# A change to a kernel

A Trainium2 kernel in raw Bass. Each change is traced through the code before it is run; then its result is given, and at the end why.

## The inputs

From the reference program:

~~~python
kernel_name = 'mk_seq_postln_d1_jaxref_r4_94e149'
~~~

The reference program's inputs, by name, type and shape:

~~~text
L0_attn_x: float32 [16, 1024, 256]
L0_attn_qW: float32 [4, 64, 64]
L0_attn_qb: float32 [4, 64]
L0_attn_kW: float32 [4, 64, 64]
L0_attn_kb: float32 [4, 64]
L0_attn_vW: float32 [4, 64, 64]
L0_attn_vb: float32 [4, 64]
L0_attn_oW: float32 [4, 64, 64]
L0_attn_ob: float32 [4, 64]
L0_attn_J: float32 [256]
L0_ffn_router_w: float32 [16, 256]
L0_ffn_correction_bias: float32 [16]
L0_ffn_gate_w: float32 [16, 256, 64]
L0_ffn_up_w: float32 [16, 256, 64]
L0_ffn_down_w: float32 [16, 64, 256]
L0_ffn_shared_gate_w: float32 [512, 256]
L0_ffn_shared_up_w: float32 [512, 256]
L0_ffn_shared_down_w: float32 [256, 512]
~~~

## The kernel

This version passes the check below. Parts that the changes do not touch are left out, as marked.

~~~python
from contextlib import ExitStack
import concourse.bass as bass
import numpy as np
from concourse import mybir
ALU = mybir.AluOpType
ACT = mybir.ActivationFunctionType
F32 = mybir.dt.float32
F16 = mybir.dt.float16
BF16 = mybir.dt.bfloat16
AX = mybir.AxisListType.X
P = 128
B, T, D = 16, 1024, 256
HEADS, DH, COMP = 16, 16, 64
NHG = 4
ST = T // P
QS = 256.0
SIGN = {(1, 0): -1.0, (2, 0): -1.0, (3, 0): -1.0, (2, 1): -1.0, (3, 2): -1.0, (1, 3): -1.0}
NTOK = B * T
TB = 512
NTB = NTOK // TB
SUB = TB // P
E, EH, HS = 16, 64, 512
# ... lines 23 to 25 left out
XS = 256.0
RSQRT = ("x", "half", "y0", "u1", "v1", "y1", "u2", "v2", "y2", "u3", "v3", "y3")
def rsqrt(dve, V, S, rnd, last, y, x, u, eps, scale):
    def step(ins):
        ins.then_inc(S.sem, 1)
    I32 = mybir.dt.int32
    S.wait(dve, rnd, last)
    step(V.tensor_scalar(u, x, eps, scale, ALU.add, ALU.mult))
    S.wait(dve, rnd, "x")
    step(V.tensor_scalar(y.bitcast(I32), u.bitcast(I32), 1, None, ALU.logical_shift_right))
    S.wait(dve, rnd, "half")
    step(V.tensor_scalar(y.bitcast(I32), y.bitcast(I32), -1.0, float(0x5f3759df), ALU.mult, ALU.add))
    for n in (1, 2, 3):
        S.wait(dve, rnd, f"y{n - 1}")
        step(V.tensor_tensor(x, y, y, ALU.mult))
        S.wait(dve, rnd, f"u{n}")
        step(V.scalar_tensor_tensor(out=x, in0=x, scalar=-0.5, in1=u, op0=ALU.mult, op1=ALU.mult))
        S.wait(dve, rnd, f"v{n}")
        step(V.scalar_tensor_tensor(out=y, in0=x, scalar=1.5, in1=y, op0=ALU.add, op1=ALU.mult))
class Steps:
    def __init__(self, sem, names):
        self.sem, self.at, self.n = sem, {s: i + 1 for i, s in enumerate(names)}, len(names)
    def wait(self, eng, rnd, step):
        eng.wait_ge(self.sem, rnd * self.n + self.at[step])
# ... lines 50 to 56 left out
def attention(nc, x, qW, qb, kW, kb, vW, vb, oW, ob, J, x1):
    xrows = x.rearrange("b t d -> (b t) d")
    with ExitStack() as ctx:
        def sb(name, shape, dt=F32):
            return ctx.enter_context(nc.sbuf_tensor(name, shape, dt))
        def sem(name):
            return ctx.enter_context(nc.semaphore(name))
        qk = sb("qk", [P, 2, 2, HEADS // 2, T], F16)
        vall = sb("v_all", [P, 2, ST, D])
        vstat = sb("v_stat", [P, ST, 4, 2, DH])
        prob = sb("prob", [P, 8, T])
        osb = sb("osb", [P, T])
        onorm = sb("o_norm", [P, T])
        rden = sb("rden", [P, 2, 16])
# ... lines 71 to 78 stand in the diff
        qkn = sb("qkn", [P, 2, 4, COMP])
        n2 = sb("n2", [P, 2, COMP])
# ... lines 81 to 87 stand in the diff
        bqkv = sb("bqkv", [P, 3, D])
        bo = sb("bo", [P, D])
        id32 = sb("id32", [P, P])
        jt = sb("jt", [P, 4])
        st6 = sb("st6", [P, ST, 6])
        mv = sb("mv", [P, ST, 2])
        rstd = sb("rstd", [P, ST])
        ru = sb("ru", [P, ST])
        spare = sb("spare", [P, 1])
        pspare = sb("pspare", [P, ST])
        base = prob[:, 0:3, :].rearrange("p a b -> p (a b)")
        wbase = base[:, 0:768].rearrange("p (m w o) -> p m w o", m=3, w=4)
        wobase = base[:, 768:1024].rearrange("p (w o) -> p w o", w=4)
        bbase = base[:, 1024:2048].rearrange("p (m w o) -> p m w o", m=4, w=4)
# ... lines 102 to 112 stand in the diff
        pool_setup = sem("pool_setup")
        dve_setup = sem("dve_setup")
        act_setup = sem("act_setup")
        w_max = sem("w_max")
        x_loaded = sem("x_loaded")
        y_loaded = sem("y_loaded")
        y_biased = sem("y_biased")
        x1_stored = sem("x1_stored")
        scores_done = sem("scores_done")
        exp_done = sem("exp_done")
        pv_done = sem("pv_done")
        v_staged = sem("v_staged")
# ... lines 125 to 131 stand in the diff
        PE_QK = Steps(sem("pe_qk"), ["q", "k"])
        PE_V = Steps(sem("pe_v"), ["v"])
        DV_QKV = Steps(sem("dve_qkv"), ["qk", "sq", "n2a", "n2", *RSQRT, "norm", "qhi", "khi", "qlo", "klo", "qdup", "kdup"])
        DV_V = Steps(sem("dve_v"), ["v"])
        DV_LN = Steps(sem("dve_ln"), [f"stats{s}" for s in range(ST)] + [f"mean{s}" for s in range(ST)] + [*RSQRT]
                      + [f"out{s}" for s in range(ST)])
        DV_NORM = Steps(sem("dve_norm"), ["o0", "o1", "r0", "m0", "r1", "m1"])
        DV_OT = Steps(sem("dve_ot"), ["n0", "n1"])
        NW = 6 + 4
        block = ctx.enter_context(nc.Block())
        def each_iteration(eng, prologue, body, tail, batch_end=lambda b, par: None):
            def batch(b, par, edge):
                for hg in range(NHG):
                    body(b * 4 + hg, hg, b, par, edge)
                batch_end(b, par)
            prologue()
            batch(0, 0, "first")
# ... lines 149 to 151 left out
            batch(B - 3, 1, "")
            batch(B - 2, 0, "last but one")
            batch(B - 1, 1, "last")
            tail()
        def products(hg, b, edge):
            if edge == "first" and hg < 2:
                return None, None
# ... lines 159 to 167 stand in the diff
            def load_x(w):
                if not (isinstance(w, int) and w == 0):
                    PL_X.wait(sp, w - 1, "lo")
                sp.dma_start(xt[:], xrows[bass.ds(w * 2 * P, 2 * P), :].rearrange("(k p) d -> p k d", p=P)).then_inc(x_loaded, 16)
            def turn_x(w, k):
# ... lines 173 to 182 stand in the diff
                sp.dma_start_transpose(qk[:, par, :, :, s * P:s * P + P].rearrange("p m a t -> p (m a) t"),
                                       parts[:, k].rearrange("p m h s d -> p (m h s d)")).then_inc(turned[k], 16)
            def prologue():
                load_x(0)
                for m, v in enumerate((qb, kb, vb, ob)):
                    sp.dma_start(bbase[:, m], v.partition_broadcast(P)).then_inc(w_loaded, 16)
                for j in range(4):
                    for second in range(2):
                        r = 32 * j + DH * second
                        sp.dma_start(wobase[r:r + DH], oW[:, DH * j:DH * j + DH].rearrange("w d o -> d w o")).then_inc(wo_loaded, 16)
# ... lines 193 to 198 left out
            def body(g, hg, b, par, edge):
# ... lines 200 to 203 left out
                if hg == 0:
                    if edge != "first":
                        sp.wait_ge(x1_stored, b * 16)
                    sp.dma_start(ysb[:, par], token_tiles(xrows, b)).then_inc(y_loaded, 16)
# ... lines 208 to 212 left out
            def store(b, par):
                DV_LN.wait(sp, b, f"out{ST - 1}")
                sp.dma_start(token_tiles(x1, b), ysb[:, par]).then_inc(x1_stored, 16)
            def batch_end(b, par):
                if isinstance(b, int) and b == 0:
                    sp.sem_inc(x1_stored, 16)
                else:
                    store(b - 1, 1 - par)
            def tail():
                store(B - 1, 1)
                sp.wait_ge(x1_stored, 16 * (B + 1))
            each_iteration(sp, prologue, body, tail, batch_end)
        @block.gpsimd
        def _(pool):
            link, count = small_math(pool, nc, pool_setup)
            link(nc.gpsimd.memset(id32[:], 0.0))
            link(nc.gpsimd.affine_select(out=id32[:], in_=id32[:], compare_op=ALU.not_equal, fill=1.0, base=0,
# ... lines 230 to 243 stand in the diff
            split_x(1, 1)
            link(nc.gpsimd.memset(rows4[:], 1.0))
            link(nc.gpsimd.affine_select(out=rows4[:], in_=rows4[:], compare_op=ALU.is_ge, fill=0.0, base=0,
                                         pattern=[[-32, 4]], channel_multiplier=1))
            link(nc.gpsimd.affine_select(out=rows4[:], in_=rows4[:], compare_op=ALU.is_ge, fill=0.0, base=DH - 1,
                                         pattern=[[32, 4]], channel_multiplier=-1))
            link(nc.gpsimd.tensor_tensor(rows4[:, 0:2], rows4[:, 0:2], rows4[:, 2:4], ALU.add))
# ... lines 251 to 254 left out
            pool.wait_ge(w_loaded, 16 * NW)
            pool.wait_ge(wo_loaded, 16 * 8)
            for i in range(4):
                for o in range(4):
                    minus = (i, o) in SIGN
                    cols = slice(o * COMP, o * COMP + COMP)
# ... lines 261 to 264 left out
                    if i == 0:
                        nc.gpsimd.tensor_copy(bo[:, cols], src).then_inc(pool_setup, 1)
                    else:
                        nc.gpsimd.tensor_tensor(bo[:, cols], bo[:, cols], src, ALU.subtract if minus else ALU.add).then_inc(pool_setup, 1)
# ... lines 269 to 275 left out
            pool.wait_ge(dve_setup, DVE_SETUP)
            def stage_v(g, hg, par, s, first):
                if not first:
                    pool.wait_ge(pv_done, (g - 1) * 2 * ST + 2 * s + 2)
# ... lines 280 to 282 left out
            def body(g, hg, b, par, edge):
                if hg == 0:
                    DV_V.wait(pool, b * ST + ST - 1, "v")
# ... lines 286 to 289 left out
                if hg == 0:
                    pool.wait_ge(y_loaded, b * 16 + 16)
                    for s in range(ST):
                        nc.gpsimd.tensor_tensor(ysb[:, par, s], ysb[:, par, s], bo[:], ALU.add).then_inc(y_biased, 1)
            each_iteration(pool, lambda: None, body, lambda: None)
        @block.scalar
        def _(act):
            for m, w in enumerate((qW, kW, vW)):
                for half in range(2):
                    act.dma_start(wbase[64 * half:64 * half + 64, m], w.rearrange("w d o -> d w o")).then_inc(w_loaded, 16)
            act.wait_ge(dve_setup, J_REDUCED)
# ... lines 301 to 306 stand in the diff
                    if n % 2 == 0 and not (hg == 0 and edge == "first" and n < 8):
                        act.wait_ge(pv_done, g * 2 * ST + n // 2 - 3)
                    if hg == 0 and edge == "first" and n == 0:
                        act.wait_ge(pool_setup, POOL_SETUP)
                    nc.scalar.activation(prob[:, n % 8, :], psS[:, n % 2, :], ACT.Exp,
                                         scale=DH ** -0.5 / (QS * QS)).then_inc(exp_done, 1)
            each_iteration(act, lambda: None, body, lambda: None)
        @block.vector
        def _(dve):
# ... lines 316 to 325 left out
            def step(S, ins):
                ins.then_inc(S.sem, 1)
# ... lines 328 to 337 left out
            def unscale_of_x(w, k):
                DV_S.wait(dve, w, "pow")
                step(DV_S, V.tensor_scalar(xun[:, k], xpow[:, k], wun[:, 0:1], None, ALU.mult))
                step(DV_S, V.tensor_scalar(xunv[:, k], xpow[:, k], wunv[:, 0:1], None, ALU.mult))
            scale_of_x(0, 0)
            V.memset(vstat[:], 1.0).then_inc(dve_setup, 1)
            c[0] += 1
            dve.wait_ge(act_setup, 1)
            link(V.tensor_reduce(jt[:, 0:1], jk, AX, ALU.add))
# ... lines 347 to 357 stand in the diff
                    else:
# ... lines 359 to 368 stand in the diff
            link(V.tensor_scalar(ones, ones, ec, None, ALU.mult))
            dve.wait_ge(w_max, 2)
            link(V.tensor_scalar(wun[:], wall[:], 1e-15, 2.0 ** -10, ALU.max, ALU.mult))
            link(V.tensor_scalar(wun[:].bitcast(mybir.dt.int32), wun[:].bitcast(mybir.dt.int32), 0x7f800000, None, ALU.bitwise_and))
            link(V.reciprocal(wpow[:], wun[:]))
            link(V.tensor_scalar(hi, flat, wpow[:, 0:1], None, ALU.mult))
            link(V.scalar_tensor_tensor(out=lo, in0=flat, scalar=wpow[:, 0:1], in1=hi, op0=ALU.mult, op1=ALU.subtract))
            link(V.tensor_tensor(wunv[:], wun[:], ec, ALU.mult))
            assert c[0] == DVE_SETUP, c[0]
            dve.sem_inc(proj_added, 1)
            unscale_of_x(0, 0)
# ... lines 380 to 395 stand in the diff
                step(S, V.tensor_tensor(qkn[:], qkb[:], qkb[:], ALU.mult))
                S.wait(dve, u, "sq")
                step(S, V.tensor_tensor(qkn[:, :, 0:2], qkn[:, :, 0:2], qkn[:, :, 2:4], ALU.add))
                S.wait(dve, u, "n2a")
                step(S, V.tensor_tensor(n2[:], qkn[:, :, 0], qkn[:, :, 1], ALU.add))
            def inverse_norms(u):
                rsqrt(dve, V, S, u, "n2", rn[:], n2[:], nu[:], 1e-6, 1.0 / (QS * QS))
            def normalise(u, buf, free):
                S.wait(dve, u, RSQRT[-1])
                for_m = rn[:].unsqueeze(2).to_broadcast([P, 2, 4, COMP])
                step(S, V.tensor_tensor(qkn[:], qkb[:], for_m, ALU.mult))
                S.wait(dve, u, "norm")
                q, k = by_head(qkn, 0), by_head(qkn, 1)
                if free is not None:
                    dve.wait_ge(turned[buf], free)
                step(S, V.tensor_copy(parts[:, buf, 0, :, 0, :], q))
                step(S, V.tensor_copy(parts[:, buf, 1, :, 0, :], k))
            def low_parts(u, buf):
                q, k = by_head(qkn, 0), by_head(qkn, 1)
                S.wait(dve, u, "qhi")
                step(S, V.tensor_tensor(parts[:, buf, 0, :, 2, :], q, parts[:, buf, 0, :, 0, :], ALU.subtract))
                S.wait(dve, u, "khi")
                step(S, V.tensor_tensor(parts[:, buf, 1, :, 1, :], k, parts[:, buf, 1, :, 0, :], ALU.subtract))
                S.wait(dve, u, "qlo")
                step(S, V.tensor_copy(parts[:, buf, 0, :, 1:4:2, :], parts[:, buf, 0, :, 0:4:2, :]))
                S.wait(dve, u, "klo")
                step(S, V.tensor_copy(parts[:, buf, 1, :, 2:4, :], parts[:, buf, 1, :, 0:2, :]))
            def norm(g, second):
                N = DV_NORM
                def turn(h):
                    dve.wait_ge(pv_done, g * 2 * ST + 2 * ST - 1 + h)
# ... lines 427 to 429 left out
                def divide(h):
                    cols = slice(512 * h, 512 * h + 512)
                    turned = osb[:, cols].rearrange("p (b r) -> p b r", r=32)
                    mine = onorm[:, cols].rearrange("p (b r) -> p b r", r=32)[:, :, DH * second:DH * second + DH]
                    N.wait(dve, g, f"o{h}")
                    step(N, V.reciprocal(rden[:, h], turned[:, :, DH]))
                    N.wait(dve, g, f"r{h}")
                    step(N, V.tensor_tensor(mine, turned[:, :, 0:DH], rden[:, h].unsqueeze(2).to_broadcast([P, 16, DH]), ALU.mult))
                    if second:
# ... lines 439 to 449 stand in the diff
                    step(DV_LN, V.bn_stats(st6[:, s, :], ysb[:, par, s, :]))
            def ln_mean(n):
                DV_LN.wait(dve, n, f"stats{ST - 1}")
                V.memset(spare[:], 0.0)
                for s in range(ST):
# ... lines 455 to 457 left out
            def ln_out(n, par, tiles=range(ST)):
                DV_LN.wait(dve, n, RSQRT[-1])
                for s in tiles:
                    step(DV_LN, V.tensor_scalar(ysb[:, par, s, :], ysb[:, par, s, :], mv[:, s, 0:1], rstd[:, s:s + 1],
                                                ALU.subtract, ALU.mult))
            def prologue():
                for u in range(ST):
                    k, w = u % 2, u // 2
# ... lines 466 to 482 stand in the diff
                def scale_next():
                    if pairs_ahead(hg, edge):
                        scale_of_x(g + 5, 1 - hg % 2)
                        unscale_of_x(g + 5, 1 - hg % 2)
# ... lines 487 to 521 stand in the diff
                    turn(h)
                for h in range(2):
                    divide(h)
                for i in range(NOG):
                    add_proj(2 * B - 1, 1, i)
                ln_stats(B - 1, 1)
                ln_mean(B - 1)
                ln_rstd(B - 1)
                ln_out(B - 1, 1)
# ... lines 531 to 557 stand in the diff
            def scores(g, hg, par, s, j, first):
                n = 4 * s + j
                if not (first and n < 2):
                    pe.wait_ge(exp_done, g * 32 + n - 1)
                pair, h = hg * 2 + j % 2, j // 2
                for e in range(2):
                    r = slice(64 * e, 64 * e + 64)
                    mm = pe.matmul(psS[:, n % 2, 512 * e:512 * e + 512], qk[r, par, 1, pair, P * s:P * s + P],
                                   qk[r, par, 0, pair, 512 * h:512 * h + 512], start=True, stop=True, tile_position=(64 * e, 0))
                mm.then_inc(scores_done, 1)
            def pv(g, s, h):
# ... lines 569 to 571 left out
                if s == 0 and not (isinstance(g, int) and g == 0):
                    DV_NORM.wait(pe, g - 1, f"o{h}")
                for j in range(4):
                    mm = pe.matmul(psO[32 * j:32 * j + 32, h, :], vstat[:, s, j].rearrange("p a d -> p (a d)"),
                                   prob[:, (4 * s + 2 * h + j // 2) % 8, 512 * (j % 2):512 * (j % 2) + 512], start=(s == 0), stop=(s == ST - 1),
                                   tile_position=(0, 32 * j))
# ... lines 578 to 645 stand in the diff
                    for k in range(2):
                        pe.wait_ge(turned[k], 16 * (b * 4 + 4))
                for s in range(ST):
                    for j in range(4):
                        scores(g, hg, par, s, j, first)
                        if j == 1 and not (first and s == 0):
# ... lines 652 to 657 left out
                        if j in (0, 2):
                            filler(g, hg, b, edge, 2 * s + j // 2)
            def tail():
# ... lines 661 to 668 stand in the diff
POOL_IDS = 2
POOL_SETUP = POOL_IDS + 8 + 4 * 8 + 1
def feed_forward(nc, x1, rw, cb, gw, uw, dw, sgw, suw, sdw, out):
    with ExitStack() as ctx:
        def sb(name, shape, dt=F32):
            return ctx.enter_context(nc.sbuf_tensor(name, shape, dt))
        def ps(name, shape):
            return ctx.enter_context(nc.psum_tensor(name, shape, F32))
        def sem(name):
            return ctx.enter_context(nc.semaphore(name))
# ... lines 679 to 699 left out
        xT = sb("xTb", [P, 2, 2, TB])
# ... lines 701 to 732 left out
        pool_setup, pe_setup, dve_setup = sem("fpool_setup"), sem("fpe_setup"), sem("fdve_setup")
# ... lines 734 to 736 left out
        PE_F = Steps(sem("pe_front"), ["x0", "x1", "logits", "comb"])
        AC_F = Steps(sem("act_front"), ["x0", "h0", "x1", "h1", "sigmoid"])
        DV_X = Steps(sem("fdve_x"), ["l0", "l1"])
# ... lines 740 to 743 left out
        DV_F = Steps(sem("dve_front"), RSTEPS)
        PE_C = Steps(sem("pe_chunk"), [f"{n}{c}" for c in range(CH) for n in ("gate", "up", "comb")[:3 if c < CR else 2]])
# ... lines 746 to 748 left out
        DV_C = Steps(sem("dve_chunk"), [f"{n}{c}" for c in range(CH) for n in ("g", "u", "h")[:3 if c < CR else 2]])
        DV_L = Steps(sem("dve_lnb"), ["y"] + [f"s{i}" for i in range(SUB)] + [f"a{i}" for i in range(SUB)] + [*RSQRT]
# ... lines 751 to 754 left out
        def tiles(eng, prologue, main, tail):
# ... lines 756 to 762 left out
        def rows(a, i):
            return a[bass.ds(i * TB, TB), :].rearrange("(s p) d -> p s d", p=P)
        def step(S, ins):
            ins.then_inc(S.sem, 1)
# ... lines 767 to 769 left out
        def _(sp):
            def load(i, k):
                sp.dma_start(xb[:, k], rows(x1, i)).then_inc(x_loaded[k], 16)
            def prologue():
                load(0, 0)
                sp.dma_start(rl[0:E], rw).then_inc(shared_loaded, 16)
                sp.dma_start(cbias[:], cb.partition_broadcast(P)).then_inc(shared_loaded, 16)
                for half in range(2):
                    sp.dma_start(wg[:, half, 0:CR, :].rearrange("p c (e h) -> p (c e) h", e=2),
                                 gw[:, P * half:P * half + P, :].rearrange("e c h -> c e h")).then_inc(loads[0], 16)
                sp.dma_start(wd[:, 0:CR, :], dw.rearrange("(c e) h o -> (e h) c o", e=2)).then_inc(loads[2], 16)
                sp.sem_inc(stored, 16)
            def store(i):
                DV_L.wait(sp, i, f"n{SUB - 1}")
                sp.dma_start(rows(out, i), y[:]).then_inc(stored, 16)
            def main(i, k, edge):
                if edge != "last":
                    if edge != "first":
                        DV_L.wait(sp, i - 1, "y")
# ... lines 789 to 791 left out
            def tail():
                store(NTB - 1)
                sp.wait_ge(stored, 16 * (NTB + 1))
            tiles(sp, prologue, main, tail)
        @block.gpsimd
        def _(pool):
# ... lines 798 to 812 left out
            pool.wait_ge(dve_setup, MAXIMA)
            nc.gpsimd.partition_all_reduce(wall[:], wmax[:], P, bass.bass_isa.ReduceOp.max).then_inc(wmax_all, 1)
        @block.scalar
        def _(act):
            def front(i, k, what):
# ... lines 818 to 821 left out
                else:
                    PE_F.wait(act, i, "logits")
                    step(AC_F, nc.scalar.activation(sc[:].rearrange("p s e -> p (s e)"), psF[:, 0:SUB * E], ACT.Sigmoid,
                                                    scale=1.0 / XS))
# ... lines 826 to 830 left out
            def prologue():
                for src, dst in ((sgw, sgl), (suw, sul), (sdw, sdl)):
                    act.dma_start(dst[:], src.rearrange("(s p) d -> p s d", p=P)).then_inc(shared_loaded, 16)
                for half in range(2):
                    act.dma_start(wu[:, half, 0:CR, :].rearrange("p c (e h) -> p (c e) h", e=2),
                                  uw[:, P * half:P * half + P, :].rearrange("e c h -> c e h")).then_inc(loads[1], 16)
                for what in range(3):
                    front(0, 0, what)
                act.wait_ge(dve_setup, SCALES)
                for m in range(3):
                    nc.scalar.activation(wh[:, m, 0], wf[:, m], ACT.Identity, scale=wscale[:, m:m + 1]).then_inc(high_setup, 1)
            def main(i, k, edge):
                for c in range(CH):
# ... lines 844 to 848 left out
                    nc.scalar.activation(sig[:, c % 2, :], psG[:, c % 2, :], ACT.Sigmoid,
                                         scale=unscale[:, 0:1]).then_inc(sig_done, 1)
# ... lines 851 to 858 left out
        def _(dve):
            V = nc.vector
            banks = [psG[:, 0], psG[:, 1], psU[:, 0], psU[:, 1], psD[:, 0], psD[:, 1]]
            dsts = [wg[:, 0, CR:], wg[:, 1, CR:], wu[:, 0, CR:], wu[:, 1, CR:], wd[:, CR:, 0:P], wd[:, CR:, P:2 * P]]
            for n, (bank, dst) in enumerate(zip(banks, dsts)):
                dve.wait_ge(pe_setup, n + 2)
                V.tensor_copy(dst, bank.rearrange("p (s t) -> p s t", t=P)).then_inc(dve_setup, 1)
                if n == 0:
                    V.tensor_copy(wr[:], psC[:, 0:2 * E].rearrange("p (a e) -> p a e", a=2)).then_inc(dve_setup, 1)
            def find_maxima(*matrices):
                dve.wait_ge(dve_setup, NS)
                for m in matrices:
                    dve.wait_ge(loads[m], 16 * NLOADS[m])
                    V.tensor_reduce(wmax[:, m:m + 1], wf[:, m], AX, ALU.max, apply_absolute_value=True).then_inc(dve_setup, 1)
            def scale_weights():
                done = MAXIMA
                def link(ins):
                    nonlocal done
                    ins.then_inc(dve_setup, 1)
                    done += 1
                    dve.wait_ge(dve_setup, done)
# ... lines 880 to 890 left out
                for m in range(3):
                    dve.wait_ge(high_setup, m + 1)
                    V.scalar_tensor_tensor(out=wh[:, m, 1], in0=wf[:, m], scalar=wscale[:, m:m + 1], in1=wh[:, m, 0],
                                           op0=ALU.mult, op1=ALU.subtract).then_inc(dve_setup, 1)
# ... lines 895 to 1055 left out
        def _(pe):
            pe.wait_ge(pool_setup, FPOOL_SETUP)
            pe.wait_ge(shared_loaded, 16 * 5)
            for a in range(2):
                mm = pe.transpose(psC[:, E * a:E * a + E], rl[0:E, P * a:P * a + P], id32[0:E, 0:E])
            mm.then_inc(pe_setup, 1)
            for src, dst in ((sgl, psG), (sul, psU)):
                for a in range(2):
                    for s in range(CS):
                        mm = pe.transpose(dst[:, a, P * s:P * s + P], src[:, s, P * a:P * a + P], id32[:])
                    mm.then_inc(pe_setup, 1)
            for r in range(2):
                for s in range(CS):
                    mm = pe.transpose(psD[:, r, P * s:P * s + P], sdl[:, r, P * s:P * s + P], id32[:])
                mm.then_inc(pe_setup, 1)
            def front_x(i, k, a, load):
# ... lines 1072 to 1075 left out
                for s in range(SUB):
                    mm = pe.transpose(psF[:, P * s:P * s + P], xb[:, k, s, P * a:P * a + P], id32[:])
                step(PE_F, mm)
            def front_logits(i, k):
                AC_F.wait(pe, i, "h1")
                for s in range(SUB):
                    for a in range(2):
                        mm = pe.matmul(psF[:, E * s:E * s + E], xT[:, k, a, P * s:P * s + P], wr[:, a, :], start=(a == 0), stop=(a == 1))
                step(PE_F, mm)
            def front_comb(i, k):
                DV_F.wait(pe, i, "c3")
                for s in range(SUB):
                    mm = pe.transpose(psFh[:, P * s:P * s + P], comb[:, s, :], idb[:])
                step(PE_F, mm)
            def gate_up(i, k, c, edge):
                for w_, ps_, name in ((wg16, psG, "gate"), (wu16, psU, "up")):
# ... lines 1092 to 1096 left out
                    for a in range(2):
                        for wp, xp in ((0, 0), (0, 1), (1, 0)):
                            mm = pe.matmul(ps_[:, c % 2, :], w_[:, wp, a, c, :], xT16[:, k, xp, a, :],
# ... lines 1100 to 1109 left out
            def down(i, c, first_tile):
# ... lines 1111 to 1115 left out
                for s in range(SUB):
                    for hp, wp in ((0, 0), (0, 1), (1, 0)):
                        mm = pe.matmul(psD[:, s // 2, D * (s % 2):D * (s % 2) + D], hid16[:, c % 4, hp, P * s:P * s + P],
# ... lines 1119 to 1153 left out
MAXIMA = 7 + 3
# ... lines 1155 to 1175 left out
~~~

## The check

Each version is built for the chip and then run in the instruction-level simulator with its race detector on. The run must end, and the outputs must be finite and agree with the reference within bounds. A version can fail by a data race, a semaphore race, a deadlock, NaN or inf, wrong values, a read of memory that it has not written, or a refusal by the build. The simulator fills memory that was never written with NaN and refuses most reads of bytes that still belong to an earlier tile. The race detector takes semaphore waits and drains, with what follows from them, as order. Queue order serves between TensorE's matmuls and transposes, except in the row-tile case below; on another engine it does not order a compute instruction's write after an earlier compute instruction's read, whatever the distance. It also counts as data races, when nothing orders them, two engines on one PSUM bank and 32-partition quadrant, reads included; two matmuls from different row tiles of one tiling mode into one bank and quadrant; and two Pool instructions in which different Q7 cores both read or both write the same 16 partitions, the cores being counted from each operand's start partition. A wait on an engine's compute instruction covers its earlier compute instructions. Most reads of SBUF or PSUM bytes last written under another tensor's name are refused, padding included.

## Change 1, to the kernel above

~~~diff
--- before.py
+++ after.py
@@ -71,8 +71,8 @@
         ot = sb("ot", [P, T])
         ysb = sb("y", [P, 2, ST, D])
         xt = sb("x_tile", [P, 2, D])
-        x16 = sb("x_parts", [P, 2, 2, D], F16)
-        xT = sb("xT", [P, 2, 2, 2, 2, P], F16)
+        x16 = sb("x_parts", [P, 2, 2, 4, 2, COMP], F16)
+        xT = sb("xT", [P, 2, 2, 2, 4, P], F16)
         xpow, xinv, xun, xunv = (sb(n, [P, 2, 2]) for n in ("x_pow", "x_inv", "x_un", "x_unv"))
         wpow, wall, wun, wunv = (sb(n, [P, 1]) for n in ("wq_pow", "wq_all", "wq_un", "wq_unv"))
         qkb = sb("qkb", [P, 2, 4, COMP])
@@ -81,7 +81,7 @@
         rn = sb("rn", [P, 2, COMP])
         nu = sb("nu", [P, 2, COMP])
         parts = sb("parts", [P, 2, 2, HEADS, 4, DH], F16)
-        wqkv = sb("wqkv", [P, 2, 2, 3, D], F16)
+        wqkv = sb("wqkv", [P, 2, 4, 2, D], F16)
         wo = sb("wo", [P, 2, D])
         half = sb("half", [P, 2, 2])
         rows4 = sb("rows4", [P, 4])
@@ -102,11 +102,10 @@
         jrow = base[:, 2048:2304]
         jk = base[:, 2304:2560]
         wtmp = base[:, 2560:3072].rearrange("p (m o) -> p m o", m=2)
-        wfull = prob[:, 3:5, :].rearrange("p a b -> p (a b)")[:, 0:1536].rearrange("p (a m o) -> p a m o", a=2, m=3)
+        wfull = prob[:, 3:5, :].rearrange("p a b -> p (a b)").rearrange("p (c m o) -> p c m o", c=4, m=2)
         psS = ctx.enter_context(nc.psum_tensor("psS", [P, 2, T], F32))
         psO = ctx.enter_context(nc.psum_tensor("psO", [P, 2, 512], F32))
-        pr0 = ctx.enter_context(nc.psum_tensor("pr0", [P, 512], F32))
-        pr1 = ctx.enter_context(nc.psum_tensor("pr1", [P, 512], F32))
+        pr = ctx.enter_context(nc.psum_tensor("pr", [P, 2, 512], F32))
         j_loaded = sem("j_loaded")
         w_loaded = sem("w_loaded")
         wo_loaded = sem("wo_loaded")
@@ -125,7 +124,7 @@
         proj_done = sem("proj_done")
         proj_added = sem("proj_added")
         DV_S = Steps(sem("dve_scale"), ["max", "clamp", "pow", "inv", "un", "unv"])
-        PL_X = Steps(sem("pool_x"), ["hi", "xs", "lo"])
+        PL_X = Steps(sem("pool_x"), ["xs", "hi", "lo"])
         x_turned = sem("x_turned")
         turned = [sem(f"qk_turned{k}") for k in range(2)]
         sp_passed = sem("sp_passed")
@@ -159,9 +158,10 @@
             return b * 2 + hg // 2 - 1, (0, 1) if hg % 2 == 0 else (2, 3)
         def pairs_ahead(hg, edge):
             return {"last": 0, "last but one": min(NHG - 1 - hg, 2)}.get(edge, 2)
-        OGROUPS = [(0, 0), (1, 2), (0, 4), (1, 6)]
+        OGROUPS = [0, 2, 4, 6]
         NOG = len(OGROUPS)
-        PIECES = ("q a", "k a", "q b", "k b", "out 0", "out 1", "v a", "v b")
+        PIECES = {0: "qk a", 1: "qk a", 3: "out 0", 4: "out 0", 6: "qk b", 7: "qk b", 9: "out 1", 10: "out 1", 12: "v", 13: "v"}
+        PART = {0: 0, 1: 1, 3: 0, 4: 1, 6: 0, 7: 1, 9: 0, 10: 1, 12: 0, 13: 1}
         @block.sync
         def _(sp):
             sp.dma_start(jrow, J.partition_broadcast(P)).then_inc(j_loaded, 16)
@@ -173,10 +173,10 @@
                 PL_X.wait(sp, w, "lo")
                 sp.sem_inc(sp_passed, 1)
                 if not (isinstance(w, int) and w < 2):
-                    PE_V.wait(sp, 2 * (w - 2) + 1, "v")
+                    PE_V.wait(sp, w - 2, "v")
                     sp.sem_inc(sp_passed, 1)
-                sp.dma_start_transpose(xT[:, k].rearrange("p k t a b -> p (k t a) b"),
-                                       x16[:].rearrange("p k t d -> p (k t d)")).then_inc(x_turned, 16)
+                sp.dma_start_transpose(xT[:, k].rearrange("p t k c b -> p (t k c) b"),
+                                       x16[:].rearrange("p t k c e r -> p (t k c e r)")).then_inc(x_turned, 16)
             def turn_qk(u, k, par, s):
                 DV_QKV.wait(sp, u, "kdup")
                 sp.sem_inc(sp_passed, 1)
@@ -230,14 +230,16 @@
                                          pattern=[[-1, P]], channel_multiplier=1))
             def split_x(w, k):
                 G, by = nc.gpsimd, xinv[:, k].unsqueeze(2).to_broadcast([P, 2, D])
+                twice = xt[:].rearrange("p k (c r) -> p (k c) r", r=COMP).unsqueeze(2).to_broadcast([P, 8, 2, COMP])
+                hi, lo = (x16[:, t].rearrange("p k c e r -> p (k c) e r") for t in range(2))
                 DV_S.wait(pool, w, "inv")
+                G.tensor_tensor(xt[:], xt[:], by, ALU.mult).then_inc(PL_X.sem, 1)
+                PL_X.wait(pool, w, "xs")
                 if not (isinstance(w, int) and w == 0):
                     pool.wait_ge(x_turned, 16 * w)
-                G.tensor_tensor(x16[:, :, 0], xt[:], by, ALU.mult).then_inc(PL_X.sem, 1)
+                G.tensor_copy(hi, twice).then_inc(PL_X.sem, 1)
                 PL_X.wait(pool, w, "hi")
-                G.tensor_tensor(xt[:], xt[:], by, ALU.mult).then_inc(PL_X.sem, 1)
-                PL_X.wait(pool, w, "xs")
-                G.tensor_tensor(x16[:, :, 1], xt[:], x16[:, :, 0], ALU.subtract).then_inc(PL_X.sem, 1)
+                G.tensor_tensor(lo, twice, hi, ALU.subtract).then_inc(PL_X.sem, 1)
             split_x(0, 0)
             pool.wait_ge(w_max, 1)
             nc.gpsimd.partition_all_reduce(wall[:], wpow[:], P, bass.bass_isa.ReduceOp.max).then_inc(w_max, 1)
@@ -301,6 +303,11 @@
             nc.scalar.activation(jk, jrow, ACT.Sin).then_inc(act_setup, 1)
             act.wait_ge(dve_setup, J_SUMMED)
             nc.scalar.activation(jt[:, 1:2], jt[:, 0:1], ACT.Exp, scale=0.1 / D).then_inc(act_setup, 1)
+            act.wait_ge(w_loaded, 16 * NW)
+            for i in range(4):
+                for o in range(4):
+                    nc.scalar.activation(wfull[64:P, i, :, o * COMP:o * COMP + COMP], wbase[64:P, 1:3, o ^ i, :], ACT.Copy,
+                                         scale=SIGN.get((i, o), 1.0)).then_inc(act_setup, 1)
             def body(g, hg, b, par, edge):
                 for n in range(4 * ST):
                     act.wait_ge(scores_done, g * 32 + n + 1)
@@ -347,11 +354,10 @@
             assert c[0] == J_SUMMED
             dve.wait_ge(w_loaded, 16 * NW)
             for i in range(4):
-                rows = slice(64 * (i % 2), 64 * (i % 2) + 64)
                 for o in range(4):
                     sgn = SIGN.get((i, o), 1.0)
                     cols = slice(o * COMP, o * COMP + COMP)
-                    V.tensor_scalar(wfull[rows, i // 2, :, cols], wbase[rows, :, o ^ i, :], sgn, None, ALU.mult).then_inc(dve_setup, 1)
+                    V.tensor_scalar(wfull[0:64, i, :, cols], wbase[0:64, 0:3:2, o ^ i, :], sgn, None, ALU.mult).then_inc(dve_setup, 1)
                     src = bbase[:, 0:3, o ^ i, :]
                     if i == 0:
                         V.tensor_copy(bqkv[:, :, cols], src).then_inc(dve_setup, 1)
@@ -359,10 +365,10 @@
                         V.tensor_tensor(bqkv[:, :, cols], bqkv[:, :, cols], src, ALU.add if sgn > 0 else ALU.subtract).then_inc(dve_setup, 1)
                 c[0] += 8
                 dve.wait_ge(dve_setup, c[0])
-            dve.wait_ge(act_setup, 2)
+            dve.wait_ge(act_setup, 2 + 16)
             ec = jt[:, 1:2]
-            flat = wfull.rearrange("p a m o -> p (a m o)")
-            hi, lo = (wqkv[:, t].rearrange("p a m o -> p (a m o)") for t in range(2))
+            flat = wfull.rearrange("p c m o -> p (c m o)")
+            hi, lo = (wqkv[:, t].rearrange("p c m o -> p (c m o)") for t in range(2))
             V.tensor_reduce(wpow[:], flat, AX, ALU.max, apply_absolute_value=True).then_inc(w_max, 1)
             link(V.tensor_scalar(bqkv[:, 2], bqkv[:, 2], ec, None, ALU.mult))
             ones = vstat[:, :, :, 1, :].rearrange("p s j d -> p (s j) d")
@@ -380,16 +386,16 @@
             S = DV_QKV
             def by_head(a, m):
                 return a[:, m].rearrange("p c (j d) -> p (c j) d", j=4)
-            def take_qk(u, k, pair, qk=pr1):
+            def take_qk(u, k, pair, banks=pr[:]):
                 PE_QK.wait(dve, u, "k")
-                step(S, V.scalar_tensor_tensor(out=qkb[:].rearrange("p m c o -> p (m c o)"), in0=qk[:, 0:512],
-                                               scalar=xun[:, pair, k:k + 1], in1=bqkv[:, 0:2].rearrange("p m o -> p (m o)"),
+                step(S, V.scalar_tensor_tensor(out=qkb[:].rearrange("p m c o -> p m (c o)"), in0=banks[:, :, 0:D],
+                                               scalar=xun[:, pair, k:k + 1], in1=bqkv[:, 0:2],
                                                op0=ALU.mult, op1=ALU.add))
-            def take_v(u, k, pair, par, s, staged, v=None):
-                PE_V.wait(dve, u + (v is None and k == 0), "v")
+            def take_v(w, k, pair, par, s, staged):
+                PE_V.wait(dve, w, "v")
                 if staged is not None:
                     dve.wait_ge(v_staged, staged)
-                step(DV_V, V.scalar_tensor_tensor(out=vall[:, par, s, :], in0=pr0[:, D * k:D * k + D] if v is None else v[:, 0:D], scalar=xunv[:, pair, k:k + 1],
+                step(DV_V, V.scalar_tensor_tensor(out=vall[:, par, s, :], in0=pr[:, k, 0:D], scalar=xunv[:, pair, k:k + 1],
                                                in1=bqkv[:, 2], op0=ALU.mult, op1=ALU.add))
             def squares(u):
                 S.wait(dve, u, "qk")
@@ -439,11 +445,11 @@
                         N.wait(dve, g, f"m{h}")
                         step(DV_OT, V.transpose(ot[:, cols], onorm[:, cols]))
                 return turn, divide
-            def add_proj(pr, par, i):
-                bank, t = OGROUPS[i]
-                dve.wait_ge(proj_done, pr * NOG + i + 1)
-                dst = ysb[:, par, t:t + 2].rearrange("p s d -> p (s d)")
-                V.tensor_tensor(dst, dst, (pr1 if bank else pr0)[:], ALU.add).then_inc(proj_added, 1)
+            def add_proj(n, par, i):
+                t = OGROUPS[i]
+                dve.wait_ge(proj_done, n * NOG + i + 1)
+                dst = ysb[:, par, t:t + 2]
+                V.tensor_tensor(dst, dst, pr[:, :, 0:D], ALU.add).then_inc(proj_added, 1)
             def ln_stats(n, par):
                 dve.wait_ge(proj_added, (n + 1) * 2 * NOG + 1)
                 for s in range(ST):
@@ -466,17 +472,19 @@
                     if k == 0:
                         scale_of_x(w + 1, (w + 1) % 2)
                         unscale_of_x(w + 1, (w + 1) % 2)
-                    take_qk(u, k, w % 2, psS[:, 0, 512 * k:])
+                    take_qk(u, k, w % 2, psS[:, k].rearrange("p (m c) -> p m c", m=2))
                     squares(u)
                     inverse_norms(u)
-                    take_v(u, k, w % 2, 0, u, None, psS[:, 1, 512 * k:])
+                    if k:
+                        for tile in range(2):
+                            take_v(w, tile, w % 2, 0, 2 * w + tile, None)
                     normalise(u, k, 16 * (u // 2) if u > 1 else None)
                     low_parts(u, k)
             def body(g, hg, b, par, edge):
                 nxt, prep = 1 - par, edge != "last"
                 ua, ub = (g + 4) * 2, (g + 4) * 2 + 1
                 norm_group = not (edge == "first" and hg == 0)
-                pr, two = products(hg, b, edge)
+                n, two = products(hg, b, edge)
                 po = 1 - par if hg < 2 else par
                 norm_1, norm_2 = (edge != "first" and hg == h for h in (2, 3))
                 staged = None if edge == "first" else b * NHG * ST
@@ -487,35 +495,35 @@
                 if norm_group:
                     turn, divide = norm(g - 1, hg % 2 == 0)
                     turn(0)
+                    divide(0)
                     turn(1)
-                    divide(0)
-                scale_next()
-                if norm_group:
-                    divide(1)
+                for k, u in enumerate((ua, ub)):
+                    if prep:
+                        take_qk(u, k, hg % 2)
+                        squares(u)
+                        inverse_norms(u)
+                        normalise(u, k, 16 * (g + 4))
+                    if two:
+                        if hg == 2 and k == 0:
+                            dve.wait_ge(y_biased, b * ST + ST)
+                        add_proj(n, po, two[k])
+                    if prep:
+                        low_parts(u, k)
+                    if k == 0:
+                        scale_next()
+                        if norm_group:
+                            divide(1)
                 if norm_1:
                     ln_stats(b - 1, 1 - par)
                 if norm_2:
                     ln_rstd(b - 1)
                 if prep:
-                    for k, u in enumerate((ua, ub)):
-                        take_qk(u, k, hg % 2)
-                        squares(u)
-                        inverse_norms(u)
-                        normalise(u, k, 16 * (g + 4))
-                        low_parts(u, k)
-                if two:
-                    if hg == 2:
-                        dve.wait_ge(y_biased, b * ST + ST)
-                    add_proj(pr, po, two[0])
-                    add_proj(pr, po, two[1])
+                    for k in range(2):
+                        take_v(g + 4, k, hg % 2, nxt, hg * 2 + k, staged)
                 if norm_1:
                     ln_mean(b - 1)
-                if prep:
-                    take_v(ua, 0, hg % 2, nxt, hg * 2, staged)
                 if norm_2:
                     ln_out(b - 1, 1 - par)
-                if prep:
-                    take_v(ub, 1, hg % 2, nxt, hg * 2 + 1, staged)
             def tail():
                 turn, divide = norm(4 * B - 1, True)
                 for h in range(2):
@@ -531,27 +539,24 @@
             each_iteration(dve, prologue, body, tail)
         @block.tensor
         def _(pe):
-            def project(m, k, buf, out_, parts_of_c=range(2)):
-                for a in parts_of_c:
+            def project(slot, tiles, buf, banks, done, part=None):
+                for c in range(4) if part is None else (2 * part, 2 * part + 1):
                     for xp, wp in ((0, 0), (1, 0), (0, 1)):
-                        mm = pe.matmul(out_, xT[:, buf, k, xp, a, :], wqkv[:, wp, a, m, :], start=(a == 0 and xp == wp),
-                                       stop=(a == 1 and wp == 1), skip_group_check=True)
-                return mm
-            def project_qk(m, k, buf, half):
-                mm = project(m, k, buf, pr1[:, D * m:D * m + D], half)
-                if 1 in half:
-                    mm.then_inc(PE_QK.sem, 1)
-            def project_v(k, buf, half):
-                mm = project(2, k, buf, pr0[:, D * k:D * k + D], half)
-                if 1 in half:
-                    mm.then_inc(PE_V.sem, 1)
-            def out_proj(pr, hp, i, half=range(2)):
-                bank, t0 = OGROUPS[i]
-                DV_OT.wait(pe, pr, "n0" if t0 < 4 else "n1")
-                for t in half:
-                    mm = pe.matmul((pr1 if bank else pr0)[:, D * t:D * t + D], ot[:, P * (t0 + t):P * (t0 + t) + P],
-                                   wo[:, hp, :], start=True, stop=True, skip_group_check=True)
-                if 1 in half:
+                        for e in range(2):
+                            r = slice(64 * e, 64 * e + 64)
+                            mm = pe.matmul(banks[:, e, 0:D], xT[r, buf, xp, tiles[e], c, :], wqkv[r, wp, c, slot, :],
+                                           start=(c == 0 and xp == wp), stop=(c == 3 and wp == 1), tile_position=(64 * e, 0),
+                                           skip_group_check=True)
+                if part != 0:
+                    mm.then_inc(done, 1)
+            def out_proj(n, hp, i, part):
+                t0 = OGROUPS[i]
+                DV_OT.wait(pe, n, "n0" if t0 < 4 else "n1")
+                for e in range(2):
+                    t, r = e ^ part, slice(64 * e, 64 * e + 64)
+                    mm = pe.matmul(pr[:, t, 0:D], ot[r, P * (t0 + t):P * (t0 + t) + P], wo[r, hp, :], start=(part == 0),
+                                   stop=(part == 1), tile_position=(64 * e, 0), skip_group_check=True)
+                if part:
                     mm.then_inc(proj_done, 1)
             def added(pr, i):
                 pe.wait_ge(proj_added, pr * NOG + i + 2)
@@ -578,68 +583,53 @@
                 mm.then_inc(pv_done, 1)
             def prologue():
                 pe.wait_ge(dve_setup, DVE_SETUP)
-                for u in range(ST):
-                    w, k = u // 2, u % 2
-                    if k == 0:
-                        pe.wait_ge(x_turned, 16 * (w + 1))
-                    if u >= 2:
-                        DV_QKV.wait(pe, u - 2, "qk")
-                    for m in range(2):
-                        project(m, k, w % 2, psS[:, 0, 512 * k + D * m:512 * k + D * m + D]).then_inc(PE_QK.sem, 1)
-                    if u >= 2:
-                        DV_V.wait(pe, u - 2, "v")
-                    project(2, k, w % 2, psS[:, 1, 512 * k:512 * k + D]).then_inc(PE_V.sem, 1)
+                for w in range(ST // 2):
+                    pe.wait_ge(x_turned, 16 * (w + 1))
+                    for k in range(2):
+                        if w:
+                            DV_QKV.wait(pe, 2 * w - 2 + k, "qk")
+                        project(0, (k, k), w % 2, psS[:, k].rearrange("p (m c) -> p m c", m=2), PE_QK.sem)
+                    if w:
+                        DV_V.wait(pe, 2 * w - 1, "v")
+                    project(1, (0, 1), w % 2, pr[:], PE_V.sem)
                 for k in range(2):
-                    DV_V.wait(pe, ST - 2 + k, "v")
+                    DV_QKV.wait(pe, ST - 2 + k, "qk")
                 pe.wait_ge(pool_setup, POOL_SETUP)
             def filler(g, hg, b, edge, slot):
+                if slot not in PIECES:
+                    return
                 prep = edge != "last"
-                pr, two = products(hg, b, edge)
+                n, two = products(hg, b, edge)
                 hp = (hg // 2 - 1) % 2
                 ua, ub = (g + 4) * 2, (g + 4) * 2 + 1
-                buf = hg % 2
-                piece, half = PIECES[slot // 2], range(2) if slot % 2 else ()
-                if not half:
-                    return
-                opens = 0 in half
-                if prep and piece == "q a":
+                piece, part = PIECES[slot], PART.get(slot)
+                opens = part != 1
+                if prep and piece == "qk a":
                     if opens:
                         pe.wait_ge(x_turned, 16 * (g + 5))
-                        if hg == 0 and edge != "first":
-                            added(2 * b - 2, 3)
-                        elif hg == 3 or hg and edge != "first":
-                            added(b * 2 + (hg - 1) // 2 - 1, 1 if hg % 2 else 3)
-                        elif hg:
-                            DV_QKV.wait(pe, ua - 1, "qk")
-                    project_qk(0, 0, buf, half)
-                if prep and piece == "k a":
-                    project_qk(1, 0, buf, half)
-                if prep and piece == "q b":
-                    if opens:
+                        DV_V.wait(pe, ua - 1, "v")
+                    project(0, (0, 0), hg % 2, pr[:], PE_QK.sem, part)
+                if prep and piece == "qk b":
+                    if opens and two:
+                        added(n, two[0])
+                    elif opens:
                         DV_QKV.wait(pe, ua, "qk")
-                    project_qk(0, 1, buf, half)
-                if prep and piece == "k b":
-                    project_qk(1, 1, buf, half)
-                if two and piece == "out 0":
-                    if opens and (prep or hg == 0):
-                        DV_V.wait(pe, ua - 1, "v")
+                    project(0, (1, 1), hg % 2, pr[:], PE_QK.sem, part)
+                if prep and piece == "v":
+                    if opens and two:
+                        added(n, two[1])
                     elif opens:
-                        added(pr, two[0] - 2)
-                    out_proj(pr, hp, two[0], half)
-                if two and piece == "out 1":
-                    if opens and prep:
                         DV_QKV.wait(pe, ub, "qk")
-                    elif opens:
-                        added(pr, two[1] - 2)
-                    out_proj(pr, hp, two[1], half)
-                if prep and piece == "v a":
-                    if opens and two:
-                        added(pr, two[0])
-                    elif opens and hg:
-                        DV_V.wait(pe, ua - 1, "v")
-                    project_v(0, buf, half)
-                if prep and piece == "v b":
-                    project_v(1, buf, half)
+                    project(1, (0, 1), hg % 2, pr[:], PE_V.sem, part)
+                for k in range(2):
+                    if two and piece == f"out {k}":
+                        if opens and prep:
+                            DV_QKV.wait(pe, ub if k else ua, "qk")
+                        elif opens and hg == 0 and k == 0:
+                            DV_V.wait(pe, ua - 1, "v")
+                        elif opens:
+                            added(n, two[k] - 1)
+                        out_proj(n, hp, two[k], part)
             def body(g, hg, b, par, edge):
                 first = hg == 0 and edge == "first"
                 if hg == 0:
@@ -661,8 +651,9 @@
                 g = 4 * B - 1
                 pv(g, ST - 1, 1)
                 for i in range(NOG):
-                    added(2 * B - 1, i - 2)
-                    out_proj(2 * B - 1, 1, i)
+                    added(2 * B - 1, i - 1)
+                    for part in range(2):
+                        out_proj(2 * B - 1, 1, i, part)
             each_iteration(pe, prologue, body, tail)
 J_REDUCED, J_SUMMED = 5, 7
 DVE_SETUP = J_SUMMED + 4 * 8 + 8
~~~

### Trace

1. Hunks, in order.
- Buffers: `x16` becomes [P,2,2,4,2,64], `xT` [P,2,2,2,4,P], `wqkv` [P,2,4,2,D], `wfull` [p,4,2,256]. `pr0`/`pr1` merge into `pr` [P,2,512], two banks.
- `PL_X` order becomes xs, hi, lo. OGROUPS become 0, 2, 4, 6; PIECES and PART become slot maps.
- sync: PE_V wait per pair, new transpose views. Pool: `split_x` scales in place, then writes doubled hi and lo.
- scalar: 16 new ACT copies into `wfull[64:P]`. vector: lower half only, waits `act_setup` 18.
- vector: `take_qk` reads two banks, `take_v` counts pairs, `add_proj` reads `pr[:, :, 0:D]`, body order changes.
- tensor: `project` and `out_proj` use two 64-row tiles; prologue, filler and tail are rewritten.

2. Space. x16 goes from 2048 to 4096 B, xT from 4096 to 8192, wqkv from 6144 to 8192, so +8 KiB. The printed buffers (qk 65536, prob 32768, vall and ysb 16384 each, parts, xT and wqkv 8192 each, the rest small) come to about 191 KB, clear of about 208 KiB. PSUM: psS 4 banks, psO 2, pr 2, exactly 8.

3. Does the transpose layout agree with the matmul? x16 flattens as (t k c e r), 2048 columns, 16 blocks of 128; block (t,k,c) lands in `xT[:, buf, t, k, c]` with partition e*64+r. `project` reads `xT[r, buf, xp, tiles[e], c, :]`, r = 64e..64e+63. The component c rows sit in both halves, since hi and lo are written from `twice`. Shapes [P,8,2,64] agree on all three operands.

4. Weights. Rows 0:64 take `wbase[0:64, 0:3:2]` = q, v; rows 64:128 take `wbase[64:P, 1:3]` = k, v. Slot 0 therefore gives q from e=0 and k from e=1, and slot 1 gives v for both tiles. `wfull` has 8*256 = 2048 columns, which is prob[:, 3:5] exactly. ACT waits `w_loaded, 16 * NW` before reading; DVE waits 2+16 before the reduce. ACT did 2 increments earlier, so 18 is exact. DVE and ACT write disjoint partitions.

5. Pool order. xs overwrites xt after `DV_S.wait(pool, w, "inv")`, which follows the DVE max. hi waits xs and `x_turned, 16 * w`; lo waits hi. `load_x` and `turn_x` wait lo, still the last step.

6. Prologue on PE. w=0: k=0 writes psS banks 0,1, k=1 banks 2,3, v writes pr. w=1 waits DV_QKV u=0 and u=1 "qk", then DV_V 1. DVE takes u=0, u=1, then v of both at k=1, waiting PE_V w=0. No cycle. Before scores, DV_QKV 6 and 7 are waited; the first filler waits `DV_V` 7 before touching pr.

7. Main loop, middle trip hg=2. Slots 0,1 qk a (after DV_V ua-1); slots 3,4 out 0 (after DV_QKV ua "qk"); slots 6,7 qk b (after added two[0]); slots 9,10 out 1 (after DV_QKV ub); slots 12,13 v (after added two[1]). DVE order is take ua, add two[0], take ub, add two[1], take_v pair. Each PE wait is met by an earlier DVE item. For even hg the outputs use groups 0 and 2, needing only "n0", issued by divide(0) ahead of take_qk. For odd hg "n1" came in the previous trip. In the last batch with prep false, out 0 of hg=0 waits DV_V ua-1 and the other pieces `added(n, two[k] - 1)`. No deadlock appears.

8. Do row tiles ever share a bank in `project`? `banks[:, e, 0:D]` ties e=0 to the first bank and e=1 to the second for all c and parts. With psS, `(m c)` with c=512 is one bank each. Each bank keeps one row tile per group, and changes of piece are separated by DVE reads with waits. Clean.

9. The same question for `out_proj`: `t, r = e ^ part, slice(64 * e, 64 * e + 64)` writes `pr[:, t, 0:D]`. Part 0: e=0 (rows 0-63) to bank 0, e=1 (rows 64-127) to bank 1. Part 1: e=0 to bank 1, e=1 to bank 0. So bank 1 receives a matmul from row tile 64 and then one from row tile 0, accumulating, and bank 0 the reverse. All 128 output partitions, hence all four quadrants, are shared, both in the 64-row mode. The Trainium skill's PSUM page says that two TensorE writes from different row tiles of one mode into one bank and quadrant raise a collision, and that software must synchronise them.

10. Is there a wait between the parts? In the filler, part 0 runs at slot 3 (s=1, j=2, after scores n=6) and part 1 at slot 4 (s=2, j=0, after scores n=8). Scores n=7 and n=8 wait exp_done g*32+6 and g*32+7; the latter needs only scores n=6, issued before slot 3. Those waits do not cover part 0. The pv issue sits in omitted lines (569-571, 652-657); a full-row matmul or a wait there might order the two, so the loop instance stays open.

11. The tail settles it. The printed loop is `added(2 * B - 1, i - 1)`, then `for part in range(2): out_proj(2 * B - 1, 1, i, part)`. For i=0 the PE queue holds: e0 to bank 0, e1 to bank 1, then a DV_OT wait whose value was already met before part 0, then e0 to bank 1, e1 to bank 0. DV_OT "n0" depends on the DVE transpose of onorm, not on these matmuls. `proj_done` is incremented only after part 1, and nothing on PE waits for part 0. No pv or full-row matmul stands between. Queue order does not serve across row tiles, so e1 of part 0 against e0 of part 1 on bank 1 is unordered, and likewise e0 of part 0 against e1 of part 1 on bank 0.

12. Weighing: layouts, space, counts and the wait graph hold, and no uninitialised read appears. The certain fault is the row-tile swap in `out_proj`, unordered at least in the tail and possibly already at slots 3 and 4. The forecast is a data race reported on a `pr` bank.

Verdict before the run: it fails with a data race (chance of passing: 12 in 100).

### Result

The version deadlocked.

~~~text
DeadlockException: Deadlock detected!
simulate(): machine quiescent with 53 timeline(s) still parked — deadlock:
  core 0 I-1853: parked on SemWait { wait: SyncWait { sync_type: semaphore, id: 111, ant_name: Some("scores_done"), wait_mode: sem_ge_imm, wait_value: Some(1), wait_reg: None }, receive_overhead_ns: 4 }
  core 0 I-4740: parked on SemWait { wait: SyncWait { sync_type: semaphore, id: 123, ant_name: Some("pe_qk"), wait_mode: sem_ge_imm, wait_value: Some(4), wait_reg: None }, receive_overhead_ns: 7 }
  core 0 I-732: parked on SemWait { wait: SyncWait { sync_type: semaphore, id: 117, ant_name: Some("dve_scale"), wait_mode: sem_ge_imm, wait_value: Some(16), wait_reg: None }, receive_overhead_ns: 35 }
[cut]
~~~

## Trying a fix

I-4740 is parked on `pe_qk` at 4. `PE_QK` still names two steps, "q" and "k", so `take_qk` waits for 2*u + 2. The change lets one `project` call produce both q and k, with one `mm.then_inc(done, 1)`. The first pair gives count 2, which admits u=0. PE then projects u=2, count 3, and waits for "qk" of u=1 before u=3. DVE needs 4 for u=1, so the two wait on each other. The Pool wait `dve_scale` at 16 (w=2, "inv") and the ACT wait `scores_done` at 1 follow from this; the list is cut. The step list must hold one name per increment. Keeping "k" suits the wait in `take_qk`; a second increment would only restore an unneeded step. `PE_V` already matches.

~~~diff
--- before.py
+++ after.py
@@ -129,5 +129,5 @@
         turned = [sem(f"qk_turned{k}") for k in range(2)]
         sp_passed = sem("sp_passed")
-        PE_QK = Steps(sem("pe_qk"), ["q", "k"])
+        PE_QK = Steps(sem("pe_qk"), ["k"])
         PE_V = Steps(sem("pe_v"), ["v"])
         DV_QKV = Steps(sem("dve_qkv"), ["qk", "sq", "n2a", "n2", *RSQRT, "norm", "qhi", "khi", "qlo", "klo", "qdup", "kdup"])
~~~

With one step per tile, `take_qk` waits for u + 1, exactly what `project` has signalled in the prologue and in the loop, so the cycle goes. No space is added. A left-out wait naming "q" would break the build, which is unlikely. The larger risk is the row-tile swap of `out_proj` in step 11, which the deadlock may have hidden: the tail has no wait between the parts. That holds the chance near even. Chance of passing: 45 in 100.

The patched version deadlocked.

~~~text
DeadlockException: Deadlock detected!
simulate(): machine quiescent with 54 timeline(s) still parked — deadlock:
  core 0 I-136: parked on SemWait { wait: SyncWait { sync_type: semaphore, id: 118, ant_name: Some("pool_x"), wait_mode: sem_ge_imm, wait_value: Some(21), wait_reg: None }, receive_overhead_ns: 0 }
  core 0 I-1963: parked on SemWait { wait: SyncWait { sync_type: semaphore, id: 111, ant_name: Some("scores_done"), wait_mode: sem_ge_imm, wait_value: Some(46), wait_reg: None }, receive_overhead_ns: 8 }
  core 0 I-1965: parked on DeviceAcquire { device: Engine { engine: Activation, component: WAIT_STAGE }, role: OTHER, parts: DeviceParts { mask: 65535, mode: 0 } }
  core 0 I-5221: parked on SemWait { wait: SyncWait { sync_type: semaphore, id: 128, ant_name: Some("dve_norm"), wait_mode: sem_ge_imm, wait_value: Some(3), wait_reg: None }, receive_overhead_ns: 7 }
[cut]
~~~

### A second try, on top of the first

The first try cured its fault: no `pe_qk` wait is shown and the run reaches group 1. A second cycle now shows. I-5221 waits for `dve_norm` at 3, which is "r0" of group 0. `DV_NORM` lists o0, o1, r0, but the change puts `divide(0)` before `turn(1)`. Only o0 and the reciprocal have counted, 2, and the third count must come from DVE itself. The waits `pool_x` 21 (SP, w=6 "lo") and `scores_done` 46 (ACT, g=1, n=13) follow; the list is cut. The names must follow the new order, which keeps the change's early `divide(0)`. The tail, which turns both halves first, must interleave too, or "r0" passes early. Step 11's swap, not in this message, is closed with `half_done`: part 1 waits for part 0.

~~~diff
--- before.py
+++ after.py
@@ -123,4 +123,5 @@
         v_staged = sem("v_staged")
         proj_done = sem("proj_done")
+        half_done = sem("half_done")
         proj_added = sem("proj_added")
         DV_S = Steps(sem("dve_scale"), ["max", "clamp", "pow", "inv", "un", "unv"])
@@ -135,5 +136,5 @@
         DV_LN = Steps(sem("dve_ln"), [f"stats{s}" for s in range(ST)] + [f"mean{s}" for s in range(ST)] + [*RSQRT]
                       + [f"out{s}" for s in range(ST)])
-        DV_NORM = Steps(sem("dve_norm"), ["o0", "o1", "r0", "m0", "r1", "m1"])
+        DV_NORM = Steps(sem("dve_norm"), ["o0", "r0", "m0", "o1", "r1", "m1"])
         DV_OT = Steps(sem("dve_ot"), ["n0", "n1"])
         NW = 6 + 4
@@ -529,5 +530,4 @@
                 for h in range(2):
                     turn(h)
-                for h in range(2):
                     divide(h)
                 for i in range(NOG):
@@ -553,10 +553,11 @@
                 t0 = OGROUPS[i]
                 DV_OT.wait(pe, n, "n0" if t0 < 4 else "n1")
+                if part:
+                    pe.wait_ge(half_done, n * NOG + i + 1)
                 for e in range(2):
                     t, r = e ^ part, slice(64 * e, 64 * e + 64)
                     mm = pe.matmul(pr[:, t, 0:D], ot[r, P * (t0 + t):P * (t0 + t) + P], wo[r, hp, :], start=(part == 0),
                                    stop=(part == 1), tile_position=(64 * e, 0), skip_group_check=True)
-                if part:
-                    mm.then_inc(proj_done, 1)
+                mm.then_inc(proj_done if part else half_done, 1)
             def added(pr, i):
                 pe.wait_ge(proj_added, pr * NOG + i + 2)
~~~

Every `dve_norm` wait now counts steps in issue order, in body and tail. PE's wait on "o1" rises to 4 of 6, and the steps ahead of it need nothing later from PE. `half_done` gains one count per output group, as `proj_done` does, and part 0 always precedes its wait, so the row tiles are ordered without a cycle. Left-out uses of `DV_NORM`, and a further fault not yet reached, remain the risks. Chance of passing: 77 in 100.

The patched version passed the check.

The pass confirms the one-name `PE_QK` list and the reordered `DV_NORM` in the full check, not on a chip. Both deadlocks are cured. `half_done` also went in on the last try, so no run tested it alone; it orders part 1 after part 0 and gives up their overlap, perhaps needlessly in the filler. The first try's "the tail has no wait between the parts" is false as written: `DV_OT.wait` stands there, but orders neither part.

## Why change 1 failed

A `Steps` wait computes its count from the name list alone, as `rnd * self.n + self.at[step]` shows, so the list must hold one name per increment, in the order of issue. Before the change, two increments per tile supplied "q" and "k", from `project(...).then_inc(PE_QK.sem, 1)` in the prologue and from `project_qk` in the loop, and the body issued `turn(0)`, `turn(1)`, `divide(0)`, which matched `DV_NORM`.

Two ways of breaking that rule showed in turn: one increment for two names, then names in another order than the instructions. In the first, DVE and PE came to wait on each other; in the second, DVE waited for a count that only its own later steps could give.

Both repairs are cures. The arithmetic is the code's own and depends on no checker rule, so a chip would hang as well (not run).

The trace in hindsight. Step 6 went wrong. It says "DVE takes u=0, u=1" and "No cycle" without evaluating `PE_QK.wait(dve, u, "k")`.

Step 7's "No deadlock appears" is false too, as the first try's run showed. It follows the order of the pieces but never compares `turn(0)`, `divide(0)`, `turn(1)` with the names in `DV_NORM`. Step 12's claim that "counts and the wait graph hold" repeats both errors and is false.

The swap of row tiles in steps 9 and 11 is a further fault by the PSUM page's rule, but the first two runs deadlocked and reported no race, so neither of them showed it. The patched version does not have it: `pe.wait_ge(half_done, n * NOG + i + 1)` orders part 1 after part 0.

To carry over. When a change merges or reorders instructions that increment a `Steps` semaphore, compare the names in its list, in number and order, with the increments issued per round, and evaluate the first two waits in numbers.
